# A change to a kernel

A Trainium2 kernel in raw Bass. Each change is traced through the code before it is run; then its result is given, and at the end why.

## The inputs

The reference program's inputs, by name, type and shape:

~~~text
x: float32 [2048, 64]
adj: int32 [2048, 2048]
L0_gnn_W: float32 [64, 64]
L0_gnn_a: float32 [128, 1]
L1_gnn_w_k: float32 [64, 8]
L1_gnn_w_q: float32 [64, 8]
L2_gnn_W: float32 [64, 64]
L2_gnn_a: float32 [128, 1]
L3_gnn_W: float32 [64, 64]
L3_gnn_a: float32 [128, 1]
~~~

## The kernel

This version passes the check below. Parts that the changes do not touch are left out, as marked.

~~~python
from contextlib import ExitStack
import concourse.bass as bass
from concourse import mybir
ALU = mybir.AluOpType
ACT = mybir.ActivationFunctionType
F32 = mybir.dt.float32
BF16 = mybir.dt.bfloat16
F16 = mybir.dt.float16
F8 = mybir.dt.float8e4
U8 = mybir.dt.uint8
AX_X = mybir.AxisListType.X
def graph_layers(nc, x_in, adj_in, weights_in, out, slopes):
    PART = 128
    F = 64
    N = x_in.shape[1] // F * PART
    NT = N // PART
    GT = 4
    NG = NT // GT
    GW = GT * PART
    FV = F + 1
    E = 8
    NL = 3
    LW = 2 * F + 2
    STACK = 9 * E
    STACKM = STACK + 3
    SCORE_SCALE = 1.0 / float(E) ** 0.5
    LN_EPS = 1e-5
    LENGTH_BOUND = float(F) ** 0.5 * 1.001
    HALF = F * 2
    VP = 2 * FV
    PART_SCALE = 2.0 ** 12
    LN_PART_SCALE = 12 * 0.6931471805599453
    HIDE = 2.0 ** 40
    with ExitStack() as ctx:
        def sb(name, shape, dt):
            return ctx.enter_context(nc.sbuf_tensor(name, shape, dt))
        def sem(name):
            return ctx.enter_context(nc.semaphore(name))
        adj = sb("adj", [PART, NG, NT, GW], U8)
# ... lines 40 to 48 left out
        ident = sb("ident", [PART, PART], F32)
        identb = sb("identb", [PART, PART], BF16)
        hide = sb("hide", [PART, PART], BF16)
        ones = sb("ones", [F, PART], F32)
        cst = sb("cst", [PART, 2], F32)
        powers = sb("powers", [PART, 2, GT], F32)
        xT = sb("xT", [PART, NG, GW], F32)
        sumsT = sb("sumsT", [FV, 2, GW], F32)
        r_row = sb("r_row", [PART, NG, GW], F32)
        stackT = r_row[:, :, :].rearrange("p g i -> p (g i)").bitcast(BF16).rearrange("p (w g i) -> p w g i", w=2, g=NG)
        kT, qT = stackT[0:STACKM, 0], stackT[0:STACKM, 1]
        prob16 = prob[:, :, :, :].bitcast(F16).rearrange("p g t (a i) -> p g t a i", a=2)
        val16 = val[:, :, :, :].bitcast(F16)
        hidden = adj[:, :, :, :].bitcast(F8)
        row_max = xT
        d_col = sb("d_col", [PART, NT], F32)
        b_col = sb("b_col", [PART, 2, NT], F32)
        dmax = sb("dmax", [PART, 1], F32)
        dmax1 = sb("dmax1", [1, 1], F32)
        shift = sb("shift", [PART, NL, 4], F32)
        w_norm = sb("w_norm", [PART, NL], F32)
# ... lines 70 to 80 left out
        mx = sb("mx", [PART, 3, NT], F32)
        psum = ctx.enter_context(nc.psum_tensor("psum", [PART, 8, 512], F32))
        TR, SRC, WH, MISC = 4, 5, 6, 7
        def acc(b):
            return psum[:, 2 + b % 2, 0:GT * FV].rearrange("p (t f) -> p t f", f=FV)
        def first_sums(q):
            return psum[:, q // 2, (q % 2) * VP:(q % 2) * VP + HALF + 1]
        def product_sums(k, q):
            return psum[:, k % 2, q * HALF:(q + 1) * HALF]
        def wh(b):
            return psum[:, b, 0:GT * (F + 2)].rearrange("p (t f) -> p t f", f=F + 2)
        def tiles(g):
            return slice(g * GT, (g + 1) * GT)
        SLOT = [0, 1, 0]
# ... lines 95 to 125 left out
        sums_done = sem("sums_done")
        sumsT_ready = sem("sumsT_ready")
# ... lines 128 to 138 left out
        x_ready = sem("x_ready")
        hn_ready = sem("hn_ready")
# ... lines 141 to 143 left out
        stackT_done = sem("stackT_done")
        stackT_ready = sem("stackT_ready")
        parts_step = sem("parts_step")
        hidden_ready = sem("hidden_ready")
        adj_back = sem("adj_back")
        max_scores = sem("max_scores")
        rowmax_ready = sem("rowmax_ready")
        rowmax_turned = sem("rowmax_turned")
        mx_ready = sem("mx_ready")
        m_step = sem("m_step")
        mT_done = sem("mT_done")
        mT_ready = sem("mT_ready")
        scores_done = sem("scores_done")
        exp_done = sem("exp_done")
        part_act = sem("part_act")
        part_dve = sem("part_dve")
        pa_ready = sem("pa_ready")
# ... lines 161 to 165 left out
        res_ready = sem("res_ready")
        def norm_at(layer, g):
            if layer == 0:
                return 2 * g
            if layer == "h":
                return 2 * g + 1
            return 2 * NG + (layer - 1) * NG + g
        def turn_at(al, g):
            return {0: 0, "h": 1, 1: 2, 2: 3}[al] * NG + g
        LAYER = [0, 2, 3]
        TERM = [1.0, 0.5, 0.0, 1.0 / 6.0]
        block = ctx.enter_context(nc.Block())
        @block.sync
        def _(sp):
            sp.dma_start(x[:, :, :], x_in.rearrange("p (t f) -> p t f", f=F)).then_inc(x_loaded, 16)
            sp.dma_start(wts[:, :], weights_in).then_inc(w_loaded, 16)
            for g in range(NG):
                sp.wait_ge(x_ready, 3 * NG + g + 1)
                sp.dma_start(out[:, g * GT * F:(g + 1) * GT * F],
                             x[:, tiles(g), :].rearrange("p t f -> p (t f)")).then_inc(stored, 16)
            sp.wait_ge(stored, 16 * NG)
        def norm_pool(pool, i, is_h):
            b = i % 2
            pool.wait_ge(mv_ready, i + 1)
            if is_h:
                pool.tensor_scalar(v[:, b, :], mv[:, b, :, 1], float(F), 1e-24, ALU.mult, ALU.max).then_inc(v_ready, 1)
            else:
                pool.tensor_scalar(v[:, b, :], mv[:, b, :, 1], LN_EPS, None, ALU.add).then_inc(v_ready, 1)
            pool.wait_ge(v_ready, i + 1)
            pool.tensor_tensor(rstd[:, b, :], v[:, b, :], powers[:, 0, :], ALU.pow).then_inc(rstd_ready, 1)
        @block.gpsimd
        def _(pool):
            pool.memset(ident[:, :], 0.0).then_inc(zeroed, 1)
            for g in range(NG):
                for c in range(4):
                    pool.dma_start(adj[:, g, 4 * c:4 * c + 4, :],
                                   adj_in[g, :, 4 * c * GW:(4 * c + 4) * GW].rearrange("p (t i) -> p t i", i=GW),
                                   max_dma_last_dim=8192).then_inc(adj_loaded[4 * g + c], 16)
                    if g == 0 and c == 0:
                        pool.wait_ge(zeroed, 1)
                        pool.affine_select(out=ident[:, :], in_=ident[:, :], compare_op=ALU.not_equal, fill=1.0,
                                           base=0, pattern=[[-1, PART]], channel_multiplier=1).then_inc(ident_ready, 1)
            pool.wait_ge(wnorm_ready, 1)
            pool.tensor_tensor(w_norm2[:, 1:NL], w_norm[:, 1:NL], powers[:, 1, 0:NL - 1], ALU.pow).then_inc(wnorm_ready, 1)
            pool.wait_ge(wnorm_ready, 2)
            pool.tensor_scalar(shift[:, 1:NL, 0], w_norm2[:, 1:NL], LENGTH_BOUND, 1e-6, ALU.mult, ALU.add).then_inc(bound_ready, 1)
            for g in range(NG):
                norm_pool(pool, norm_at(0, g), False)
                norm_pool(pool, norm_at("h", g), True)
            for layer in range(1, 4):
                for g in range(NG):
                    norm_pool(pool, norm_at(layer, g), False)
        def turned_act(act, n, g):
            act.wait_ge(tr_done, n + 1)
            act.activation(xT[0:F, g, :], psum[0:F, TR, :], ACT.Copy).then_inc(xT_ready, 1)
        def weights_act(act, al, g):
            k = al * NG + g
            act.wait_ge(shift_ready, 3 * (al + 1))
            act.wait_ge(d_ready, k + 1)
            act.activation(b_col[:, al % 2, tiles(g)], d_col[:, tiles(g)], ACT.Exp, bias=shift[:, al, 2:3],
                           scale=1.0 - slopes[al]).then_inc(b_ready, 1)
            act.activation(val[:, SLOT[al], tiles(g), F], d_col[:, tiles(g)], ACT.Exp, bias=shift[:, al, 3:4],
                           scale=slopes[al]).then_inc(weight_ready, 1)
        def row_act(act, al, g):
            k = al * NG + g
            act.wait_ge(src_done, k + 1)
            act.activation(r_row[:, g, :], psum[:, SRC, :], ACT.Relu, bias=shift[:, al, 1:2],
                           scale=1.0 - slopes[al]).then_inc(relu_ready, 1)
            act.wait_ge(relu_ready, k + 1)
            act.activation(r_row[:, g, :], r_row[:, g, :], ACT.Exp, scale=-1.0).then_inc(r_ready, 1)
        def elu_act(act, al, g):
            k = al * NG + g
            act.wait_ge(h_ready, k + 1)
            act.activation(e[:, k % 2], h[:, k % 2], ACT.Relu, scale=-1.0).then_inc(neg_ready, 1)
            act.wait_ge(neg_ready, k + 1)
            act.activation(e[:, k % 2], e[:, k % 2], ACT.Exp, scale=-1.0).then_inc(e_ready, 1)
        def next_inputs_act(act, al, g):
            turned_act(act, turn_at(al, g), g)
            weights_act(act, al, g)
            row_act(act, al, g)
        def hide_act(act, g):
            act.wait_ge(p_ready, (g + 1) * NT)
            for c in range(4):
                t = slice(4 * c, 4 * c + 4)
                act.activation(hidden[:, g, t, :], adj[:, g, t, :], ACT.Copy, bias=-1.0, saturate=False).then_inc(hidden_ready, 1)
        def show_act(act, g):
            for c in range(4):
                t = slice(4 * c, 4 * c + 4)
                act.activation(adj[:, g, t, :], hidden[:, g, t, :], ACT.Copy, bias=1.0).then_inc(adj_back, 1)
        def sums_act(act, k):
            act.wait_ge(sums_done, k + 1)
            if k > 1:
                act.wait_ge(acc_done, k - 1)
            act.activation(sumsT[:, k % 2, :], psum[0:FV, k % 2, :], ACT.Copy).then_inc(sumsT_ready, 1)
        def layer1_act(act):
            for g in range(NG):
                for which, dst in ((0, kT), (1, qT)):
                    act.wait_ge(stackT_done, 2 * g + which + 1)
                    act.activation(dst[0:STACKM, g, :], turned_stack(which), ACT.Copy).then_inc(stackT_ready, 1)
            for g in range(NG):
                act.wait_ge(mT_done, g + 1)
                act.activation(kT[0:STACKM, g, :], turned_stack(g % 2), ACT.Copy).then_inc(mT_ready, 1)
            for n in range(NG * NT // 2):
                act.wait_ge(scores_done, n + 1)
                act.activation(pair(n), pair(n), ACT.Exp, scale=SCORE_SCALE, bias=cst[:, 1:2]).then_inc(exp_done, 1)
                if part_by_act(n):
                    act.wait_ge(exp_done, n + 1)
                    act.activation(attention(n)[:, :, 0, :], pair(n), ACT.Copy).then_inc(part_act, 1)
            for g in range(NG):
                show_act(act, g)
            for g in range(NG):
                next_inputs_act(act, 1, g)
        def pair(n):
            return psum[:, 2 + 2 * (n % 3):4 + 2 * (n % 3), :]
        def attention(n):
            g, c = divmod(n, NT // 2)
            return prob16[:, g, 2 * c:2 * c + 2]
        def part_by_act(n):
            return n % 4 != 3
        def turned_stack(which):
            return psum[0:STACKM, [SRC, MISC][which], :].bitcast(BF16)[:, 0:GW]
        @block.scalar
        def _(act):
            act.wait_ge(consts_ready, 1)
            for g in range(NG):
                turned_act(act, turn_at(0, g), g)
            for g in range(NG):
                weights_act(act, 0, g)
            for g in range(NG):
                row_act(act, 0, g)
            for al in range(NL):
                for g in range(NG):
                    sums_act(act, al * NG + g)
                    elu_act(act, al, g)
                    if al == 0:
                        turned_act(act, turn_at("h", g), g)
                        hide_act(act, g)
                    if al == 1:
                        next_inputs_act(act, 2, g)
                if al == 0:
                    layer1_act(act)
        def block_dve(dve, al, g, jt):
            if jt == 0:
                dve.wait_ge(r_ready, al * NG + g + 1)
                if al > 0:
                    dve.wait_ge(adj_back, 4 * (g + 1))
                if al == 1:
                    dve.wait_ge(va_done, 3 * NG + g + 1)
                if al == 2:
                    dve.wait_ge(sums_done, NG + g + 1)
            if jt % GT == 0:
                dve.wait_ge(b_ready, al * NG + jt // GT + 1)
                if al == 0:
                    dve.wait_ge(adj_loaded[4 * g + jt // 4], 16)
            dve.scalar_tensor_tensor(out=prob[:, g, jt, :], in0=r_row[:, g, :], scalar=b_col[:, al % 2, jt:jt + 1],
                                     in1=adj[:, g, jt, :], op0=ALU.max, op1=ALU.mult).then_inc(p_ready, 1)
        def elu_dve(dve, al, g, step):
            k = al * NG + g
            b = k % 2
            a = acc(g)
            if step == 0:
                dve.wait_ge(acc_done, k + 1)
                dve.reciprocal(rinv[:, tiles(g)], a[:, :, F]).then_inc(rinv_ready, 1)
            if step == 1:
                dve.wait_ge(rinv_ready, k + 1)
                dve.tensor_tensor(h[:, b], a[:, :, 0:F], rinv[:, tiles(g)].unsqueeze(2).to_broadcast([PART, GT, F]),
                                  ALU.mult).then_inc(h_ready, 1)
            if step == 2:
                dve.wait_ge(h_ready, k + 1)
                dve.scalar_tensor_tensor(out=y[:, tiles(g), :], in0=h[:, b], scalar=0.0, in1=x[:, tiles(g), :],
                                         op0=ALU.max, op1=ALU.add).then_inc(y0_ready, 1)
            if step == 3:
                dve.wait_ge(e_ready, k + 1)
                dve.wait_ge(y0_ready, k + 1)
                dve.scalar_tensor_tensor(out=y[:, tiles(g), :], in0=e[:, b], scalar=-1.0, in1=y[:, tiles(g), :],
                                         op0=ALU.add, op1=ALU.add).then_inc(y_ready, 1)
        def norm_dve(dve, i, g, step, src, dst, given, count, done):
            b = i % 2
            if step == 0:
                dve.wait_ge(given, count)
                for q in range(GT):
                    last = dve.bn_stats(stats[:, b, q, :], src[:, g * GT + q, 0:F])
                last.then_inc(stats_ready, 1)
            if step == 1:
                dve.wait_ge(stats_ready, i + 1)
                for q in range(GT):
                    last = dve.bn_aggr(mv[:, b, q, :], stats[:, b, q, :])
                last.then_inc(mv_ready, 1)
            if step == 2:
                dve.wait_ge(mv_ready, i + 1)
                dve.wait_ge(rstd_ready, i + 1)
                for q in range(GT):
                    last = dve.tensor_scalar(dst[:, g * GT + q, :], src[:, g * GT + q, 0:F], mv[:, b, q, 0:1],
                                             rstd[:, b, q:q + 1], ALU.subtract, ALU.mult)
                last.then_inc(done, 1)
        def layer_norm_dve(dve, layer, g, step):
            norm_dve(dve, norm_at(layer, g), g, step, y, x, y_ready, layer * NG + g + 1, x_ready)
        def d_dve(dve, al, g):
            dve.wait_ge(wh_done, al * NG + g + 1)
            dve.tensor_copy(d_col[:, tiles(g)], wh(g if al == 0 else WH)[:, :, F + 1]).then_inc(d_ready, 1)
        def values_dve(dve, al, g):
            dve.wait_ge(weight_ready, al * NG + g + 1)
            v_g = val[:, SLOT[al], tiles(g), :]
            dve.tensor_tensor(v_g[:, :, 0:F], wh(g if al == 0 else WH)[:, :, 0:F],
                              v_g[:, :, F:F + 1].to_broadcast([PART, GT, F]), ALU.mult).then_inc(val_ready, 1)
        def split_rows_dve(dve, g):
            dve.wait_ge(hn_ready, g + 1)
            rows = y[:, tiles(g), :]
            v16 = val16[:, 1, tiles(g), :]
            dve.tensor_scalar(v16[:, :, 0:F], rows, PART_SCALE, None, ALU.mult).then_inc(parts_step, 1)
            dve.wait_ge(parts_step, 2 * g + 1)
            dve.scalar_tensor_tensor(out=v16[:, :, F:HALF], in0=rows, scalar=PART_SCALE, in1=v16[:, :, 0:F],
                                     op0=ALU.mult, op1=ALU.subtract).then_inc(parts_step, 1)
        def keys_dve(dve, g):
            src = psum[:, WH, 0:GT * 2 * E].rearrange("p (t f) -> p t f", f=2 * E)
            dve.wait_ge(kq_done, g + 1)
            n = 6 * g
            dve.tensor_copy(kq[:, 0], src).then_inc(kq_step, 1)
            for a in range(3):
                n += 1
                dve.wait_ge(kq_step, n)
                dve.tensor_copy(kq_part[:, a], kq[:, a]).then_inc(kq_step, 1)
                if a < 2:
                    n += 1
                    dve.wait_ge(kq_step, n)
                    dve.tensor_tensor(kq[:, a + 1], kq[:, a], kq_part[:, a], ALU.subtract).then_inc(kq_step, 1)
            dve.wait_ge(kq_step, n + 1)
            ks = k_stack[:, tiles(g), 0:STACK].rearrange("p t (a c e) -> p t a c e", a=3, c=3)
            qs = q_stack[:, tiles(g), 0:STACK].rearrange("p t (a c e) -> p t a c e", a=3, c=3)
            for a in range(3):
                dve.tensor_copy(ks[:, :, a, :, :], kq_part[:, a, :, 0:E].unsqueeze(2).to_broadcast([PART, GT, 3, E]))
                last = dve.tensor_copy(qs[:, :, :, a, :],
                                       kq_part[:, a, :, E:2 * E].unsqueeze(2).to_broadcast([PART, GT, 3, E]))
            last = dve.memset(q_stack[:, tiles(g), STACK:STACKM], 1.0)
            last.then_inc(stacks_ready, 1)
        def group_step_dve(dve, al, g, jt):
            if 2 <= jt < 6:
                elu_dve(dve, al, g, jt - 2)
            if jt in (6, 7, 10):
                layer_norm_dve(dve, LAYER[al], g, {6: 0, 7: 1, 10: 2}[jt])
            if al == 0 and jt in (11, 12, 14):
                norm_dve(dve, norm_at("h", g), g, {11: 0, 12: 1, 14: 2}[jt], x, y, x_ready, g + 1, hn_ready)
            if al == 0 and jt == 15:
                split_rows_dve(dve, g)
                keys_dve(dve, g)
            if al == 1 and jt == 11:
                d_dve(dve, 2, g)
            if al == 1 and jt == 12:
                values_dve(dve, 2, g)
        def product_dve(dve, n, g):
            k = n * NG + g
            b = k % 2
            rows = h[:, b]
            v16 = val16[:, n % 2, tiles(g), :]
            dve.wait_ge(va_done, k + 1)
            if n == 0:
                for c in range(2):
                    sums = psum[:, c, 0:2 * VP].rearrange("p (t f) -> p t f", f=VP)
                    dve.reciprocal(rinv[:, g * GT + 2 * c:g * GT + 2 * c + 2], sums[:, :, HALF])
                    last = dve.tensor_reduce(e[:, b, 2 * c:2 * c + 2, :], sums[:, :, 0:HALF].rearrange("p t (a f) -> p t f a", a=2),
                                             AX_X, ALU.add)
            else:
                last = dve.tensor_reduce(e[:, b], psum[:, b, :].rearrange("p (t a f) -> p t f a", t=GT, a=2), AX_X, ALU.add)
            last.then_inc(va_read, 1)
            dve.wait_ge(va_read, k + 1)
            dve.tensor_tensor(rows, e[:, b], rinv[:, tiles(g)].unsqueeze(2).to_broadcast([PART, GT, F]),
                              ALU.mult).then_inc(rows_ready, 1)
            dve.wait_ge(rows_ready, k + 1)
            if n < 3:
                dve.tensor_copy(v16[:, :, 0:F], rows).then_inc(va_part, 1)
                dve.wait_ge(va_part, k + 1)
                dve.tensor_tensor(v16[:, :, F:HALF], rows, v16[:, :, 0:F], ALU.subtract).then_inc(va_ready, 1)
            if n == 2:
                return
            before = x if n == 0 else y
            if n > 0:
                dve.wait_ge(res_ready, (NG if n == 3 else 0) + g + 1)
            dve.scalar_tensor_tensor(out=y[:, tiles(g), :], in0=rows, scalar=TERM[n] / PART_SCALE,
                                     in1=before[:, tiles(g), :], op0=ALU.mult,
                                     op1=ALU.add).then_inc(y_ready if n == 3 else res_ready, 1)
        def layer1_dve(dve):
            for n in range(NT * 2):
                jt, half = divmod(n, 2)
                scores = psum[:, 2 * (n % 4):2 * (n % 4) + 2, :]
                run = row_max[:, 2 * half:2 * half + 2, :]
                dve.wait_ge(max_scores, n + 1)
                if jt == 0:
                    dve.tensor_copy(run, scores).then_inc(rowmax_ready, 1)
                else:
                    dve.wait_ge(rowmax_ready, n - 1)
                    dve.tensor_tensor(run, scores, run, ALU.max).then_inc(rowmax_ready, 1)
            for g in range(NG):
                dve.wait_ge(rowmax_turned, g + 1)
                dve.tensor_reduce(mx[:, 0, tiles(g)], psum[:, g, :].rearrange("p (t j) -> p t j", j=PART), AX_X,
                                  ALU.max, negate=True).then_inc(mx_ready, 1)
            dve.wait_ge(mx_ready, NG)
            for a in range(3):
                if a:
                    dve.wait_ge(m_step, 2 * a)
                dve.tensor_copy(k_stack[:, :, STACK + a], mx[:, a, :]).then_inc(m_step, 1)
                if a < 2:
                    dve.wait_ge(m_step, 2 * a + 1)
                    dve.tensor_tensor(mx[:, a + 1, :], mx[:, a, :], k_stack[:, :, STACK + a],
                                      ALU.subtract).then_inc(m_step, 1)
            for n in range(NG * NT // 2):
                g, c = divmod(n, NT // 2)
                to = attention(n)
                if part_by_act(n):
                    dve.wait_ge(part_act, n + 1 - n // 4)
                else:
                    dve.wait_ge(exp_done, n + 1)
                    dve.tensor_copy(to[:, :, 0, :], pair(n)).then_inc(part_dve, 1)
                    dve.wait_ge(part_dve, n // 4 + 1)
                dve.tensor_tensor(to[:, :, 1, :], pair(n), to[:, :, 0, :], ALU.subtract).then_inc(pa_ready, 1)
                if g > 0 and c == 2:
                    product_dve(dve, 0, g - 1)
            product_dve(dve, 0, NG - 1)
            for n in range(1, 4):
                for g in range(NG):
                    product_dve(dve, n, g)
                    if n == 3:
                        for step in range(3):
                            layer_norm_dve(dve, 1, g, step)
                        d_dve(dve, 1, g)
                        values_dve(dve, 1, g)
        @block.vector
        def _(dve):
            dve.memset(ones[:, :], 1.0)
            dve.memset(cst[:, 0:1], 0.0)
            dve.memset(cst[:, 1:2], LN_PART_SCALE)
            dve.memset(powers[:, 0, :], -0.5)
            dve.memset(powers[:, 1, :], 0.5)
            dve.memset(val16[:, 1, :, HALF:HALF + 1], 1.0)
            dve.memset(k_stack[:, :, STACK:STACKM], 0.0).then_inc(consts_ready, 1)
            dve.wait_ge(w_loaded, 16)
            for al in range(NL):
                o = al * LW + 2 * F
                dve.tensor_copy(w_ext[:, al, 0:F], wts[:, al * LW:al * LW + F])
                dve.tensor_copy(a_rep[al][:, 0:PART], wts[:, o:o + 1].to_broadcast([F, PART]))
                last = dve.tensor_copy(a_rep[al][:, PART:PART + 2], wts[:, o:o + 2])
            last.then_inc(arep_ready, 1)
            dve.wait_ge(wa_done, 1)
            for al in range(NL):
                wa = psum[0:F, 5 + al, 0:PART + 2]
                dve.tensor_copy(w_src[:, al, :], wa[:, 0:PART])
                last = dve.tensor_copy(w_ext[:, al, F:F + 2], wa[:, PART:PART + 2])
            last.then_inc(wcopy_ready, 1)
            dve.wait_ge(wcopy_ready, 1)
            dve.tensor_tensor(w_dst2[:, :], w_ext[:, :, F + 1], w_ext[:, :, F + 1], ALU.mult).then_inc(wsq_ready, 1)
            dve.wait_ge(ident_ready, 1)
            dve.tensor_scalar(hide[:, :], ident[:, :], HIDE, None, ALU.mult)
            dve.tensor_copy(identb[:, :], ident[:, :]).then_inc(consts_ready, 1)
            dve.wait_ge(wnorm_done, 1)
            dve.tensor_copy(w_norm[:, 1:NL], psum[:, MISC, 256:256 + NL - 1]).then_inc(wnorm_ready, 1)
            for g in range(NG):
                d_dve(dve, 0, g)
            dve.wait_ge(d_ready, NG)
            dve.tensor_reduce(dmax[:, :], d_col[:, :], AX_X, ALU.max).then_inc(dmax_part, 1)
            dve.wait_ge(dmax_turned, 1)
            dve.tensor_reduce(dmax1[:, :], psum[0:1, MISC, 0:PART], AX_X, ALU.max).then_inc(dmax_one, 1)
            dve.wait_ge(dmax_spread, 1)
            dve.tensor_copy(shift[:, 0, 0:1], psum[:, MISC, 384:385]).then_inc(dmax_ready, 1)
            dve.wait_ge(dmax_ready, 1)
            for al in range(NL):
                if al == 1:
                    dve.wait_ge(bound_ready, 1)
                c = shift[:, al, 0:1]
                dve.tensor_scalar(shift[:, al, 1:2], c, 1.0 - slopes[al], None, ALU.mult).then_inc(shift_ready, 1)
                dve.tensor_scalar(shift[:, al, 2:3], c, slopes[al] - 1.0, None, ALU.mult).then_inc(shift_ready, 1)
                dve.tensor_scalar(shift[:, al, 3:4], c, -slopes[al], None, ALU.mult).then_inc(shift_ready, 1)
            for g in range(NG):
                values_dve(dve, 0, g)
            for al in range(NL):
                for g in range(NG):
                    for jt in range(NT):
                        block_dve(dve, al, g, jt)
                        if g > 0:
                            group_step_dve(dve, al, g - 1, jt)
                        elif al == 2:
                            group_step_dve(dve, 1, NG - 1, jt)
                if al != 1:
                    for jt in range(NT):
                        group_step_dve(dve, al, NG - 1, jt)
                if al == 0:
                    layer1_dve(dve)
        def turn_pe(pe, n, src, g, given, count):
            pe.wait_ge(given, count)
            if n > 0:
                pe.wait_ge(xT_ready, n)
            for q in range(GT):
                last = pe.transpose(psum[0:F, TR, q * PART:(q + 1) * PART], src[:, g * GT + q, 0:F], ident[:, :])
            last.then_inc(tr_done, 1)
        def wh_pe(pe, al, g):
            k = al * NG + g
            pe.wait_ge(xT_ready, turn_at(al, g) + 1)
            if al > 0 and g > 0:
                pe.wait_ge(val_ready, k)
# ... lines 563 to 566 left out
        def src_pe(pe, al, g):
            k = al * NG + g
            if k > 0:
                pe.wait_ge(relu_ready, k)
            pe.matmul(psum[:, SRC, :], w_src[:, al, :], xT[0:F, g, :], start=True, stop=True).then_inc(src_done, 1)
        def group_pe(pe, al, g):
            if al == 0:
                turn_pe(pe, turn_at("h", g), y, g, hn_ready, g + 1)
                pe.wait_ge(xT_ready, turn_at("h", g) + 1)
                if g > 0:
                    pe.wait_ge(stacks_ready, g)
                for q in range(GT):
                    last = pe.matmul(psum[:, WH, q * 2 * E:(q + 1) * 2 * E], xT[0:F, g, q * PART:(q + 1) * PART],
                                     wts[:, NL * LW:NL * LW + 2 * E], start=(q == 0), stop=(q == GT - 1),
                                     skip_group_check=True)
                last.then_inc(kq_done, 1)
            if al == 1:
                turn_pe(pe, turn_at(2, g), x, g, x_ready, 2 * NG + g + 1)
                wh_pe(pe, 2, g)
                src_pe(pe, 2, g)
        def turn_back_pe(pe, k):
            pe.wait_ge(sumsT_ready, k + 1)
            if k > 1:
                pe.wait_ge(h_ready, k - 1)
            for q in range(GT):
                last = pe.transpose(acc(k)[:, q, :], sumsT[:, k % 2, q * PART:(q + 1) * PART], ident[0:FV, 0:FV])
            last.then_inc(acc_done, 1)
        def group_sums_pe(pe, al, g):
            k = al * NG + g
            for jt in range(NT):
                pe.wait_ge(p_ready, k * NT + jt + 1)
                if jt % GT == 0:
                    pe.wait_ge(val_ready, al * NG + jt // GT + 1)
                if jt == 0 and al == 0:
                    pe.wait_ge(val_ready, NG)
                if jt == 0 and al == 1:
                    pe.wait_ge(va_read, 4 * NG)
                if jt == 0 and k > 1:
                    pe.wait_ge(sumsT_ready, k - 1)
                last = pe.matmul(psum[0:FV, k % 2, :], val[:, SLOT[al], jt, :], prob[:, g, jt, :],
                                 start=(jt == 0), stop=(jt == NT - 1))
                if jt == 1 and (g > 0 or al == 2):
                    turn_back_pe(pe, k - 1)
                if jt == (14 if al == 0 else 10):
                    if g > 0:
                        group_pe(pe, al, g - 1)
                    elif al == 2:
                        group_pe(pe, 1, NG - 1)
            last.then_inc(sums_done, 1)
            if g == NG - 1 and al != 1:
                turn_back_pe(pe, k)
        def turn_stack_pe(pe, which, g, stack):
            for q in range(GT):
                last = pe.transpose(turned_stack(which)[:, q * PART:(q + 1) * PART], stack[:, g * GT + q, :], identb[:, :])
            return last
        def layer1_pe(pe):
# ... lines 623 to 630 left out
            pe.wait_ge(stackT_ready, 2 * NG)
            pe.wait_ge(hidden_ready, 4 * NG)
            for n in range(NT * 2):
                jt, half = divmod(n, 2)
                if n == 0:
                    pe.wait_ge(h_ready, NG)
                if n > 3:
                    pe.wait_ge(rowmax_ready, n - 3)
                for a in range(2):
                    last = scores_pe(pe, psum[:, 2 * (n % 4) + a, :], jt, 2 * half + a, STACK)
                last.then_inc(max_scores, 1)
            pe.wait_ge(rowmax_ready, 2 * NT)
            for g in range(NG):
                for q in range(GT):
                    last = pe.transpose(psum[:, g, q * PART:(q + 1) * PART], row_max[:, g, q * PART:(q + 1) * PART],
                                        ident[:, :])
                last.then_inc(rowmax_turned, 1)
            for g in range(NG):
                pe.wait_ge(m_step, 5)
                if g > 1:
                    pe.wait_ge(mT_ready, g - 1)
                turn_stack_pe(pe, g % 2, g, k_stack).then_inc(mT_done, 1)
            pe.wait_ge(mT_ready, NG)
            pairs = NT // 2
            for n in range(NG * pairs + 2):
                if n < NG * pairs:
                    if n > 2:
                        pe.wait_ge(pa_ready, n - 2)
                    for a in range(2):
                        last = scores_pe(pe, psum[:, 2 + 2 * (n % 3) + a, :], 2 * (n % pairs) + a, n // pairs, STACKM)
                    last.then_inc(scores_done, 1)
                if n >= 2:
                    g, c = divmod(n - 2, pairs)
                    pe.wait_ge(pa_ready, n - 1)
                    if c == 0 and g > 0:
                        pe.wait_ge(va_read, g)
                    for jt in (2 * c, 2 * c + 1):
                        for q in range(GT):
                            for a in range(2):
                                last = pe.matmul(first_sums(q), prob16[:, g, jt, a, q * PART:(q + 1) * PART],
# ... lines 671 to 674 left out
            for n in range(1, 4):
                for g in range(NG):
                    k = n * NG + g
                    pe.wait_ge(va_read, max(k - 1, NG))
                    for q in range(GT):
                        for jt in range(NT):
# ... lines 681 to 683 left out
                                last = pe.matmul(product_sums(k, q), prob16[:, g, jt, a, q * PART:(q + 1) * PART],
                                                 val16[:, (n + 1) % 2, jt, 0:HALF], start=(q == 0 and jt == 0 and a == 0),
                                                 stop=(jt == NT - 1 and a == 1), skip_group_check=True)
                    last.then_inc(va_done, 1)
                    if n == 3 and g > 0:
                        inputs_pe(pe, 1, g - 1)
            inputs_pe(pe, 1, NG - 1)
        def scores_pe(pe, to, jt, g, rows):
            pe.matmul(to, hide[:, :], hidden[:, g, jt, :], start=True, stop=False)
            return pe.matmul(to, qT[0:rows, jt // GT, (jt % GT) * PART:(jt % GT + 1) * PART], kT[0:rows, g, :],
                             start=False, stop=True)
        def inputs_pe(pe, al, g):
            turn_pe(pe, turn_at(al, g), x, g, x_ready, NG * (LAYER[al] - 1) + g + 1)
            wh_pe(pe, al, g)
            src_pe(pe, al, g)
        @block.tensor
        def _(pe):
            pe.wait_ge(arep_ready, 1)
            pe.wait_ge(w_loaded, 16)
            for al in range(NL):
                last = pe.matmul(psum[0:F, 5 + al, 0:PART + 2], wts[:, al * LW + F:al * LW + 2 * F], a_rep[al],
                                 start=True, stop=True)
            last.then_inc(wa_done, 1)
            pe.wait_ge(ident_ready, 1)
            pe.wait_ge(x_loaded, 16)
            pe.wait_ge(wcopy_ready, 1)
            for g in range(NG):
                turn_pe(pe, turn_at(0, g), x, g, x_loaded, 16)
                wh_pe(pe, 0, g)
            pe.wait_ge(wsq_ready, 1)
            pe.wait_ge(consts_ready, 1)
            pe.matmul(psum[:, MISC, 256:256 + NL - 1], ones[:, :], w_dst2[:, 1:NL], start=True, stop=True).then_inc(wnorm_done, 1)
            pe.wait_ge(dmax_part, 1)
            pe.wait_ge(wnorm_ready, 1)
            pe.transpose(psum[0:1, MISC, 0:PART], dmax[:, :], ident[:, :]).then_inc(dmax_turned, 1)
            pe.wait_ge(dmax_one, 1)
            pe.matmul(psum[:, MISC, 384:385], ones[0:1, :], dmax1[:, :], start=True, stop=True).then_inc(dmax_spread, 1)
            for g in range(NG):
                src_pe(pe, 0, g)
            for al in range(NL):
                for g in range(NG):
                    group_sums_pe(pe, al, g)
                if al == 0:
                    group_pe(pe, 0, NG - 1)
                    layer1_pe(pe)
def kernel(x, adj, L0_gnn_W, L0_gnn_a, L1_gnn_w_k, L1_gnn_w_q, L2_gnn_W, L2_gnn_a, L3_gnn_W, L3_gnn_a):
# ... lines 730 to 745 left out
    args = [nc.dram_tensor(name, a.shape, _mybir.dt.from_np(a.dtype), kind="ExternalInput").ap()
            for name, a in arrays.items()]
    out = nc.dram_tensor("out_rows", x_rows.shape, _mybir.dt.float32, kind="ExternalOutput").ap()
# ... lines 749 to 752 left out
~~~

## The check

Each version is built for the chip and then run in the instruction-level simulator with its race detector on. The run must end, and the outputs must be finite and agree with the reference within bounds. A version can fail by a data race, a semaphore race, a deadlock, NaN or inf, wrong values, a read of memory that it has not written, or a refusal by the build. The simulator fills memory that was never written with NaN and refuses most reads of bytes that still belong to an earlier tile.

## Change 1, to the kernel above

~~~diff
--- before.py
+++ after.py
@@ -26,10 +26,12 @@
     SCORE_SCALE = 1.0 / float(E) ** 0.5
     LN_EPS = 1e-5
     LENGTH_BOUND = float(F) ** 0.5 * 1.001
+    BEHIND = 3
     HALF = F * 2
     VP = 2 * FV
     PART_SCALE = 2.0 ** 12
     LN_PART_SCALE = 12 * 0.6931471805599453
+    ROUNDING = 2.0 ** -8
     HIDE = 2.0 ** 40
     with ExitStack() as ctx:
         def sb(name, shape, dt):
@@ -53,14 +55,16 @@
         cst = sb("cst", [PART, 2], F32)
         powers = sb("powers", [PART, 2, GT], F32)
         xT = sb("xT", [PART, NG, GW], F32)
-        sumsT = sb("sumsT", [FV, 2, GW], F32)
+        sumsT = sb("sumsT", [PART, 2, GW], F32)
         r_row = sb("r_row", [PART, NG, GW], F32)
         stackT = r_row[:, :, :].rearrange("p g i -> p (g i)").bitcast(BF16).rearrange("p (w g i) -> p w g i", w=2, g=NG)
         kT, qT = stackT[0:STACKM, 0], stackT[0:STACKM, 1]
         prob16 = prob[:, :, :, :].bitcast(F16).rearrange("p g t (a i) -> p g t a i", a=2)
         val16 = val[:, :, :, :].bitcast(F16)
         hidden = adj[:, :, :, :].bitcast(F8)
-        row_max = xT
+        row_max = xT[:, :, :].rearrange("p g i -> p (g i)").bitcast(BF16)[:, 0:N].rearrange("p (g i) -> p g i", g=NG)
+        max_stage = sumsT[:, :, :].bitcast(BF16).rearrange("p s (a i) -> p s a i", a=2)
+        att_stage = [xT[:, 0:2, :], xT[:, 2:4, :], sumsT[:, :, :]]
         d_col = sb("d_col", [PART, NT], F32)
         b_col = sb("b_col", [PART, 2, NT], F32)
         dmax = sb("dmax", [PART, 1], F32)
@@ -147,9 +151,12 @@
         hidden_ready = sem("hidden_ready")
         adj_back = sem("adj_back")
         max_scores = sem("max_scores")
+        max_copied = sem("max_copied")
         rowmax_ready = sem("rowmax_ready")
         rowmax_turned = sem("rowmax_turned")
         mx_ready = sem("mx_ready")
+        mx_low = sem("mx_low")
+        mx_up = sem("mx_up")
         m_step = sem("m_step")
         mT_done = sem("mT_done")
         mT_ready = sem("mT_ready")
@@ -256,32 +263,54 @@
             act.wait_ge(sums_done, k + 1)
             if k > 1:
                 act.wait_ge(acc_done, k - 1)
-            act.activation(sumsT[:, k % 2, :], psum[0:FV, k % 2, :], ACT.Copy).then_inc(sumsT_ready, 1)
+            act.activation(sumsT[0:FV, k % 2, :], psum[0:FV, k % 2, :], ACT.Copy).then_inc(sumsT_ready, 1)
         def layer1_act(act):
             for g in range(NG):
                 for which, dst in ((0, kT), (1, qT)):
                     act.wait_ge(stackT_done, 2 * g + which + 1)
                     act.activation(dst[0:STACKM, g, :], turned_stack(which), ACT.Copy).then_inc(stackT_ready, 1)
+            for n in range(NT * 2):
+                if not copied_by_act(n):
+                    continue
+                jt, half = divmod(n, 2)
+                act.wait_ge(max_scores, n + 1)
+                if jt == 0:
+                    to = row_max[:, 2 * half:2 * half + 2, :]
+                else:
+                    to = max_stage[:, copies(n) % 2]
+                    if copies(n) > 4:
+                        act.wait_ge(rowmax_ready, nth_copied(copies(n) - 2) - 1)
+                act.activation(to, max_pair(n), ACT.Copy).then_inc(max_copied, 1)
             for g in range(NG):
                 act.wait_ge(mT_done, g + 1)
                 act.activation(kT[0:STACKM, g, :], turned_stack(g % 2), ACT.Copy).then_inc(mT_ready, 1)
             for n in range(NG * NT // 2):
                 act.wait_ge(scores_done, n + 1)
-                act.activation(pair(n), pair(n), ACT.Exp, scale=SCORE_SCALE, bias=cst[:, 1:2]).then_inc(exp_done, 1)
+                if n > 2:
+                    act.wait_ge(pa_ready, n - 2)
+                act.activation(att_stage[n % 3], pair(n), ACT.Exp, scale=SCORE_SCALE, bias=cst[:, 1:2]).then_inc(exp_done, 1)
                 if part_by_act(n):
                     act.wait_ge(exp_done, n + 1)
-                    act.activation(attention(n)[:, :, 0, :], pair(n), ACT.Copy).then_inc(part_act, 1)
+                    act.activation(attention(n)[:, :, 0, :], att_stage[n % 3], ACT.Copy).then_inc(part_act, 1)
             for g in range(NG):
                 show_act(act, g)
             for g in range(NG):
                 next_inputs_act(act, 1, g)
+        def max_pair(n):
+            return psum[:, 2 * (n % 4):2 * (n % 4) + 2, :]
+        def copied_by_act(n):
+            return n % 4 != 3
+        def copies(n):
+            return n + 1 - (n + 1) // 4
+        def nth_copied(i):
+            return i - 1 + (i - 1) // 3
         def pair(n):
             return psum[:, 2 + 2 * (n % 3):4 + 2 * (n % 3), :]
         def attention(n):
             g, c = divmod(n, NT // 2)
             return prob16[:, g, 2 * c:2 * c + 2]
         def part_by_act(n):
-            return n % 4 != 3
+            return n % 2 == 1
         def turned_stack(which):
             return psum[0:STACKM, [SRC, MISC][which], :].bitcast(BF16)[:, 0:GW]
         @block.scalar
@@ -293,17 +322,20 @@
                 weights_act(act, 0, g)
             for g in range(NG):
                 row_act(act, 0, g)
-            for al in range(NL):
+            for g in range(NG):
+                sums_act(act, g)
+                if g > 0:
+                    turned_act(act, turn_at("h", g - 1), g - 1)
+                elu_act(act, 0, g)
+                hide_act(act, g)
+            turned_act(act, turn_at("h", NG - 1), NG - 1)
+            layer1_act(act)
+            for al in range(1, NL):
                 for g in range(NG):
                     sums_act(act, al * NG + g)
                     elu_act(act, al, g)
-                    if al == 0:
-                        turned_act(act, turn_at("h", g), g)
-                        hide_act(act, g)
                     if al == 1:
                         next_inputs_act(act, 2, g)
-                if al == 0:
-                    layer1_act(act)
         def block_dve(dve, al, g, jt):
             if jt == 0:
                 dve.wait_ge(r_ready, al * NG + g + 1)
@@ -398,20 +430,28 @@
                                        kq_part[:, a, :, E:2 * E].unsqueeze(2).to_broadcast([PART, GT, 3, E]))
             last = dve.memset(q_stack[:, tiles(g), STACK:STACKM], 1.0)
             last.then_inc(stacks_ready, 1)
-        def group_step_dve(dve, al, g, jt):
-            if 2 <= jt < 6:
-                elu_dve(dve, al, g, jt - 2)
-            if jt in (6, 7, 10):
-                layer_norm_dve(dve, LAYER[al], g, {6: 0, 7: 1, 10: 2}[jt])
-            if al == 0 and jt in (11, 12, 14):
-                norm_dve(dve, norm_at("h", g), g, {11: 0, 12: 1, 14: 2}[jt], x, y, x_ready, g + 1, hn_ready)
-            if al == 0 and jt == 15:
+        def group_step_dve(dve, al, g, at):
+            if 6 <= at < 10:
+                elu_dve(dve, al, g, at - 6)
+            if at in (10, 11, 13):
+                layer_norm_dve(dve, LAYER[al], g, {10: 0, 11: 1, 13: 2}[at])
+            if al == 0 and at in (14, 15, 17):
+                norm_dve(dve, norm_at("h", g), g, {14: 0, 15: 1, 17: 2}[at], x, y, x_ready, g + 1, hn_ready)
+            if al == 0 and at == 18:
                 split_rows_dve(dve, g)
+            if al == 0 and at == 20:
                 keys_dve(dve, g)
-            if al == 1 and jt == 11:
+            if al == 1 and at == 19:
                 d_dve(dve, 2, g)
-            if al == 1 and jt == 12:
+            if al == 1 and at == 20:
                 values_dve(dve, 2, g)
+        def blocks_dve(dve, first, groups):
+            for n in range(first, (len(groups) + 2) * NT):
+                if n < len(groups) * NT:
+                    block_dve(dve, *groups[n // NT], n % NT)
+                for k, (al, g) in enumerate(groups):
+                    if n >= (k + 1) * NT:
+                        group_step_dve(dve, al, g, n - (k + 1) * NT)
         def product_dve(dve, n, g):
             k = n * NG + g
             b = k % 2
@@ -446,19 +486,30 @@
         def layer1_dve(dve):
             for n in range(NT * 2):
                 jt, half = divmod(n, 2)
-                scores = psum[:, 2 * (n % 4):2 * (n % 4) + 2, :]
                 run = row_max[:, 2 * half:2 * half + 2, :]
-                dve.wait_ge(max_scores, n + 1)
                 if jt == 0:
-                    dve.tensor_copy(run, scores).then_inc(rowmax_ready, 1)
+                    continue
+                if copied_by_act(n):
+                    dve.wait_ge(max_copied, copies(n))
+                    scores = max_stage[:, copies(n) % 2]
                 else:
-                    dve.wait_ge(rowmax_ready, n - 1)
-                    dve.tensor_tensor(run, scores, run, ALU.max).then_inc(rowmax_ready, 1)
+                    dve.wait_ge(max_scores, n + 1)
+                    scores = max_pair(n)
+                if jt == 1:
+                    dve.wait_ge(max_copied, copies(n - 2))
+                else:
+                    dve.wait_ge(rowmax_ready, n - 3)
+                dve.tensor_tensor(run, scores, run, ALU.max).then_inc(rowmax_ready, 1)
             for g in range(NG):
                 dve.wait_ge(rowmax_turned, g + 1)
-                dve.tensor_reduce(mx[:, 0, tiles(g)], psum[:, g, :].rearrange("p (t j) -> p t j", j=PART), AX_X,
-                                  ALU.max, negate=True).then_inc(mx_ready, 1)
+                dve.tensor_reduce(mx[:, 0, tiles(g)], psum[:, g, 0:GW // 2].bitcast(BF16).rearrange("p (t j) -> p t j", j=PART),
+                                  AX_X, ALU.max, negate=True).then_inc(mx_ready, 1)
             dve.wait_ge(mx_ready, NG)
+            dve.tensor_scalar(mx[:, 1, :], mx[:, 0, :], 1.0 - ROUNDING, None, ALU.mult).then_inc(mx_low, 1)
+            dve.wait_ge(mx_low, 1)
+            dve.scalar_tensor_tensor(out=mx[:, 0, :], in0=mx[:, 0, :], scalar=1.0 + ROUNDING, in1=mx[:, 1, :],
+                                     op0=ALU.mult, op1=ALU.min).then_inc(mx_up, 1)
+            dve.wait_ge(mx_up, 1)
             for a in range(3):
                 if a:
                     dve.wait_ge(m_step, 2 * a)
@@ -471,13 +522,13 @@
                 g, c = divmod(n, NT // 2)
                 to = attention(n)
                 if part_by_act(n):
-                    dve.wait_ge(part_act, n + 1 - n // 4)
+                    dve.wait_ge(part_act, n // 2 + 1)
                 else:
                     dve.wait_ge(exp_done, n + 1)
-                    dve.tensor_copy(to[:, :, 0, :], pair(n)).then_inc(part_dve, 1)
-                    dve.wait_ge(part_dve, n // 4 + 1)
-                dve.tensor_tensor(to[:, :, 1, :], pair(n), to[:, :, 0, :], ALU.subtract).then_inc(pa_ready, 1)
-                if g > 0 and c == 2:
+                    dve.tensor_copy(to[:, :, 0, :], att_stage[n % 3]).then_inc(part_dve, 1)
+                    dve.wait_ge(part_dve, n // 2 + 1)
+                dve.tensor_tensor(to[:, :, 1, :], att_stage[n % 3], to[:, :, 0, :], ALU.subtract).then_inc(pa_ready, 1)
+                if g > 0 and c == BEHIND - 1:
                     product_dve(dve, 0, g - 1)
             product_dve(dve, 0, NG - 1)
             for n in range(1, 4):
@@ -488,6 +539,8 @@
                             layer_norm_dve(dve, 1, g, step)
                         d_dve(dve, 1, g)
                         values_dve(dve, 1, g)
+                        for jt in range(g * GT, (g + 1) * GT):
+                            block_dve(dve, 1, 0, jt)
         @block.vector
         def _(dve):
             dve.memset(ones[:, :], 1.0)
@@ -535,19 +588,9 @@
                 dve.tensor_scalar(shift[:, al, 3:4], c, -slopes[al], None, ALU.mult).then_inc(shift_ready, 1)
             for g in range(NG):
                 values_dve(dve, 0, g)
-            for al in range(NL):
-                for g in range(NG):
-                    for jt in range(NT):
-                        block_dve(dve, al, g, jt)
-                        if g > 0:
-                            group_step_dve(dve, al, g - 1, jt)
-                        elif al == 2:
-                            group_step_dve(dve, 1, NG - 1, jt)
-                if al != 1:
-                    for jt in range(NT):
-                        group_step_dve(dve, al, NG - 1, jt)
-                if al == 0:
-                    layer1_dve(dve)
+            blocks_dve(dve, 0, [(0, g) for g in range(NG)])
+            layer1_dve(dve)
+            blocks_dve(dve, NT, [(al, g) for al in (1, 2) for g in range(NG)])
         def turn_pe(pe, n, src, g, given, count):
             pe.wait_ge(given, count)
             if n > 0:
@@ -589,7 +632,7 @@
             if k > 1:
                 pe.wait_ge(h_ready, k - 1)
             for q in range(GT):
-                last = pe.transpose(acc(k)[:, q, :], sumsT[:, k % 2, q * PART:(q + 1) * PART], ident[0:FV, 0:FV])
+                last = pe.transpose(acc(k)[:, q, :], sumsT[0:FV, k % 2, q * PART:(q + 1) * PART], ident[0:FV, 0:FV])
             last.then_inc(acc_done, 1)
         def group_sums_pe(pe, al, g):
             k = al * NG + g
@@ -605,14 +648,20 @@
                     pe.wait_ge(sumsT_ready, k - 1)
                 last = pe.matmul(psum[0:FV, k % 2, :], val[:, SLOT[al], jt, :], prob[:, g, jt, :],
                                  start=(jt == 0), stop=(jt == NT - 1))
+                if jt == NT - 1:
+                    last.then_inc(sums_done, 1)
                 if jt == 1 and (g > 0 or al == 2):
                     turn_back_pe(pe, k - 1)
-                if jt == (14 if al == 0 else 10):
-                    if g > 0:
-                        group_pe(pe, al, g - 1)
-                    elif al == 2:
-                        group_pe(pe, 1, NG - 1)
-            last.then_inc(sums_done, 1)
+                if al == 0 and jt == 2 and g > 1:
+                    group_pe(pe, 0, g - 2)
+                if al == 1 and jt == 11 and g == 0:
+                    inputs_pe(pe, 1, NG - 1)
+                if al == 1 and jt == 14 and g > 0:
+                    group_pe(pe, 1, g - 1)
+                if al == 2 and jt == 14 and g == 0:
+                    group_pe(pe, 1, NG - 1)
+            if g == NG - 1 and al == 0:
+                group_pe(pe, 0, NG - 2)
             if g == NG - 1 and al != 1:
                 turn_back_pe(pe, k)
         def turn_stack_pe(pe, which, g, stack):
@@ -634,16 +683,18 @@
                 jt, half = divmod(n, 2)
                 if n == 0:
                     pe.wait_ge(h_ready, NG)
-                if n > 3:
-                    pe.wait_ge(rowmax_ready, n - 3)
+                if n > 3 and copied_by_act(n - 4):
+                    pe.wait_ge(max_copied, copies(n - 4))
+                elif n > 3:
+                    pe.wait_ge(rowmax_ready, n - 5)
                 for a in range(2):
-                    last = scores_pe(pe, psum[:, 2 * (n % 4) + a, :], jt, 2 * half + a, STACK)
+                    last = scores_pe(pe, max_pair(n)[:, a, :], jt, 2 * half + a, STACK)
                 last.then_inc(max_scores, 1)
-            pe.wait_ge(rowmax_ready, 2 * NT)
+            pe.wait_ge(rowmax_ready, 2 * NT - 2)
             for g in range(NG):
                 for q in range(GT):
-                    last = pe.transpose(psum[:, g, q * PART:(q + 1) * PART], row_max[:, g, q * PART:(q + 1) * PART],
-                                        ident[:, :])
+                    last = pe.transpose(psum[:, g, :].bitcast(BF16)[:, q * PART:(q + 1) * PART],
+                                        row_max[:, g, q * PART:(q + 1) * PART], identb[:, :])
                 last.then_inc(rowmax_turned, 1)
             for g in range(NG):
                 pe.wait_ge(m_step, 5)
@@ -652,16 +703,16 @@
                 turn_stack_pe(pe, g % 2, g, k_stack).then_inc(mT_done, 1)
             pe.wait_ge(mT_ready, NG)
             pairs = NT // 2
-            for n in range(NG * pairs + 2):
+            for n in range(NG * pairs + BEHIND):
                 if n < NG * pairs:
                     if n > 2:
-                        pe.wait_ge(pa_ready, n - 2)
+                        pe.wait_ge(exp_done, n - 2)
                     for a in range(2):
-                        last = scores_pe(pe, psum[:, 2 + 2 * (n % 3) + a, :], 2 * (n % pairs) + a, n // pairs, STACKM)
+                        last = scores_pe(pe, pair(n)[:, a, :], 2 * (n % pairs) + a, n // pairs, STACKM)
                     last.then_inc(scores_done, 1)
-                if n >= 2:
-                    g, c = divmod(n - 2, pairs)
-                    pe.wait_ge(pa_ready, n - 1)
+                if n >= BEHIND:
+                    g, c = divmod(n - BEHIND, pairs)
+                    pe.wait_ge(pa_ready, n - BEHIND + 1)
                     if c == 0 and g > 0:
                         pe.wait_ge(va_read, g)
                     for jt in (2 * c, 2 * c + 1):
@@ -687,7 +738,6 @@
                     last.then_inc(va_done, 1)
                     if n == 3 and g > 0:
                         inputs_pe(pe, 1, g - 1)
-            inputs_pe(pe, 1, NG - 1)
         def scores_pe(pe, to, jt, g, rows):
             pe.matmul(to, hide[:, :], hidden[:, g, jt, :], start=True, stop=False)
             return pe.matmul(to, qT[0:rows, jt // GT, (jt % GT) * PART:(jt % GT + 1) * PART], kT[0:rows, g, :],
~~~

### Trace

1. The diff, hunk by hunk.
   - Constants BEHIND and ROUNDING are added.
   - `sumsT` grows to 128 partitions. `row_max` becomes a bf16 view of `xT`; `max_stage` views `sumsT`; `att_stage` views `xT` and `sumsT`.
   - Semaphores `max_copied`, `mx_low` and `mx_up` are added.
   - `layer1_act` gains staged score copies. Exp writes `att_stage`, and `part_by_act` becomes odd n.
   - The scalar main loop moves `turned_act("h")` one group later.
   - `group_step_dve` gets later offsets (`at` up to 20), and `blocks_dve` replaces the vector loops.
   - `layer1_dve` gets bf16 maxima and rounding bounds. Blocks of (1,0) move into its last product loop.
   - `group_sums_pe`: the `sums_done` increment is now written inside the loop, still on the last matmul, and the `group_pe` and `inputs_pe` positions change.
   - `layer1_pe` gets new waits, bf16 transposes and lag BEHIND.

2. Sizes. The adjacency loads take four chunks of four tiles per group, and `jt // 4` selects among four semaphores, so NT = 16 and NG = 4. Partition growth of `sumsT` does not change its bytes per partition. `max_stage` is [128, 2, 2, 512] bf16, and `row_max` is 2048 bf16 in `xT[:, 0:2]`.

3. Max phase. `copies(n)` gives 1, 2, 3, 3, 4, 5, 6, 6, 7 for n = 0 to 8, and `nth_copied` gives 0, 1, 2, 4, 5, 6, 8.
   - Is a stage slot overwritten early? For n=5 (copies 5) the scalar engine waits `rowmax_ready` >= nth_copied(3)-1 = 1, the increment of vector op n=2, which read that slot.
   - PE at n=7 reuses the banks of n=3 with `rowmax_ready` >= 2, the count after op 3. At n=31 it waits for 26, op 27.
   - The vector engine makes 30 increments, matching `2 * NT - 2`.
   - The initial copies n=0 and 1 are covered by `max_copied` at ops 2 and 3. Closed.

4. Row-max transposes. bf16 data with `identb` go to a bf16 view of bank g, 512 contiguous elements with even runs. The reduction reads `psum[:, g, 0:GW // 2].bitcast(BF16)`, the same 1 KiB. The Trainium skill allows a VectorE PSUM read of any dtype at element alignment. The two rounding steps raise `mx_low` and `mx_up`, each waited for before its result is used, and taking the min keeps the bound above the rounded maximum for either sign. Closed.

5. Attention phase. Exp n writes `att_stage[n % 3]` after `pa_ready` >= n-2, which is the subtract of n-3. PE reuses pair banks after `exp_done` >= n-2, the exp of n-3. Odd n: `part_act` >= n // 2 + 1 gives 1 at n=1 and 16 at n=31. Even n: `part_dve` likewise gives 1 at n=0.
   - Could lag 3 deadlock with `product_dve`? At g=1 the vector engine runs pa(10), then waits `va_done`. PE finishes group 0 at its n=10 with `pa_ready` >= 8. PE's wait for `va_read` comes at n=11, after scores 11 are issued. No cycle.

6. Layer 0. (0,g)'s h-norm ends at n = 16(g+1)+17, which is jt 1 two groups on. PE runs `group_pe(0, g - 2)` at jt 2 of group g, after that point.
   - At g=2: `hn_ready` 1 comes at n=33. The scalar engine reaches `turned_act` for h 0 after `sums_act(1)`, whose `sums_done` 2 is already made. `keys_dve` for group 0 comes at n=36 and needs `kq_done` 1 from PE jt 2, whose block was n=34. Order holds.
   - At the end: `group_pe(0, NG - 2)` waits `stacks_ready` 2 (n=52) and `hn_ready` 3 (n=65); then `turn_back_pe(3)` gives `acc_done` 4, awaited at n=70. `group_pe(0, 3)` waits `hn_ready` 4 (n=81) and `stacks_ready` 3 (n=68). Keys of group 3 come at n=84, below the bound 96. Closed.

7. Norm buffers alternate with i % 2. A group's steps end at `at` 20, and the next group's begin at 22 in the same count, so no two groups interleave.

8. Layer-1 inputs. The vector loop for g=3 waits `wh_done` 8 in `d_dve(dve, 1, g)`. PE produces it through `inputs_pe(pe, 1, NG - 1)` at jt 11 of (1,0).
   - Can PE reach jt 11? It needs `p_ready` 64+12, issued during g = 0, 1, 2; `val_ready` 7 at jt 8, from values of g=2; and `va_read` 16, from `product_dve(3, 3)` before the wait.
   - The wait for `val_ready` 8 comes only at jt 12, after `inputs_pe`. This closes, and shows that the producer must precede jt 12.

9. The same question for layer 2. In `group_sums_pe` for al=2, g=0, the order inside each trip is `pe.wait_ge(p_ready, ...)`, then `if jt % GT == 0: pe.wait_ge(val_ready, al * NG + jt // GT + 1)`, then the matmul, then `if al == 2 and jt == 14 and g == 0: group_pe(pe, 1, NG - 1)`.
   - jt=0 waits 9, jt=4 waits 10, jt=8 waits 11, jt=12 waits 12.
   - `val_ready` is incremented only in `values_dve`: four for al 0, four for al 1, four for al 2. Value 12 needs `values_dve(dve, 2, 3)`.
   - That needs `weight_ready` 12, from `weights_act(2, 3)`, which waits `d_ready` 12. `d_dve(dve, 2, 3)` waits `wh_done` 12.
   - The twelfth `wh_pe` call is `wh_pe(pe, 2, 3)`, inside `group_pe(pe, 1, 3)`. Its only call is at jt 14 of (2,0), behind the wait at jt 12 on the same queue.
   - The lines of `wh_pe` are partly left out, but its call lies after the wait whatever they hold. The old code called at jt 10, before jt 12.

10. Is there another source of `val_ready` or another earlier `group_pe(1, 3)`? In al=1 the calls at jt 14 are for g-1 = 0, 1, 2, and the line after the loop acts only for al 0. There is none, so PE stops at jt 12 of (2,0).

11. The vector side closes a second cycle. In `blocks_dve` with groups (1,0)..(2,3), block (2,0) jt 12 is n=76 and waits `b_ready` 8+3+1 = 12. This comes from `weights_act(2, 3)`, after `d_ready` 12. `d_dve(dve, 2, 3)` runs at `at == 19` of k=3, so n = 64+19 = 83, behind n=76 on the same queue. The old code ran it at jt 11, before block 12.
   - Groups 0 to 2 are fine: d for group 2 is at n=67, and its `b_ready` 11 wait is at n=72.

12. Remaining reuse. The (1,0) blocks in the product loop wait `va_done` 13 before overwriting `prob[:, 0]`, and `adj_back` 4 before reading adj. `sums_act(4)` rewrites `sumsT` only after PE has consumed (1,0) products, which follow the attention reads on the vector queue. No earlier race was found in the printed lines.

13. Weighing. Steps 9 and 11 give two cycles that do not depend on timing. At (2,0) jt 12, PE waits on values whose input it would compute at jt 14; the vector engine waits on weights whose input it would copy at n=83. The phases before that closed. The forecast is a hang in the final layer, before any row is stored.

Verdict before the run: it deadlocks (chance of passing: 3 in 100).

### Result

The version deadlocked.

~~~text
DeadlockException: Deadlock detected!
simulate(): machine quiescent with 16 timeline(s) still parked — deadlock:
  Core 0: DVE waits for ACT, ACT waits for PE, PE waits for DVE.
  Core 0: DVE is stuck at I-1715 (TensorScalarPtr, kernel.py:352): b_ready (Sem142) is 1
~~~

## Trying a fix

Steps 9 and 11 found both cycles. At line 352 DVE likely needs `b_ready` 12; the printed 1 looks cut from 11. ACT awaits PE's `group_pe(1, 3)`, and PE awaits DVE's block. Inputs and copy must precede jt 12; `elu_dve(1, 3)` must follow `d_dve(2, 2)`.

~~~diff
--- before.py
+++ after.py
@@ -432,4 +432,6 @@
             last.then_inc(stacks_ready, 1)
         def group_step_dve(dve, al, g, at):
+            if al == 1:
+                at += 4
             if 6 <= at < 10:
                 elu_dve(dve, al, g, at - 6)
@@ -442,7 +444,7 @@
             if al == 0 and at == 20:
                 keys_dve(dve, g)
-            if al == 1 and at == 19:
+            if al == 1 and at == 15:
                 d_dve(dve, 2, g)
-            if al == 1 and at == 20:
+            if al == 1 and at == 16:
                 values_dve(dve, 2, g)
         def blocks_dve(dve, first, groups):
@@ -657,7 +659,7 @@
                 if al == 1 and jt == 11 and g == 0:
                     inputs_pe(pe, 1, NG - 1)
-                if al == 1 and jt == 14 and g > 0:
+                if al == 1 and jt == 10 and g > 0:
                     group_pe(pe, 1, g - 1)
-                if al == 2 and jt == 14 and g == 0:
+                if al == 2 and jt == 10 and g == 0:
                     group_pe(pe, 1, NG - 1)
             if g == NG - 1 and al == 0:
~~~

For (1,3), elu runs at n=66 to 69, the norm ends at 73, PE makes inputs at jt 10, and DVE copies `d_col` at 75 and values at 76. Thus `b_ready` 12 and `val_ready` 12 can arrive. `d_dve(2, 2)` moves to 59, before the elu. Norm buffers stay separate. Layer 0 is untouched. A wrong value in the staged attention, hidden by the hang, remains the main risk. Chance of passing: 85 in 100.

The patched version passed the check.

The pass confirms that with layer 1's elu and norm steps four trips earlier, its `d_dve` and `values_dve` eight trips earlier, and its `group_pe` calls at jt 10, both cycles are gone; the patched version was not run on a chip. It cures the fault. It gives up the later placing for (1,0) to (1,2), which were not stuck; the code also shows a narrower place, shifting only (1,3), with its elu still behind `d_dve(2, 2)`. Neither half was run alone.

## Why change 1 failed

Each queue runs in order, so a value must be produced before the first wait on the same queue that depends on it. The printed loops decide it: layer 2's first group waits for all four groups of layer-1 results by its jt 12. Before the change, `group_pe` at jt 10 and `d_dve` at jt 11 came ahead of that.

A chip would hang too (not run): the Trainium skill, under hang debugging, names unsatisfiable semaphore waits as a usual cause.

The trace in hindsight. The forecast was right, and step 11 decided it. Step 13 is false in "PE waits on values": with the vector engine held at n=76, PE parks first on `p_ready` 141, while 140 have come; `val_ready` 12 would be the next wait. Step 9's `val_ready` cycle is still real, and the patched version removes it with jt 10. Steps 9 and 11 omit that `x_ready` 12, at n=77, is also late. Step 9 noted that parts of `wh_pe` are left out but did not rest on them. The pass bears out, for the simulator, the closures in steps 3 to 6 and 8, whose lines or offsets stay. Step 7's counts are those of the failing version: in the patched one, in trips after a layer-1 group's last block, its steps end at 12 and the next layer-1 group's begin at 18, so they still do not interleave.

To carry over. When pipeline steps are delayed relative to the next group's blocks, compare at each layer boundary the trip that produces every semaphore value with the trip on the same in-order queue that first waits for it, on each engine of the ring.
